# Expert weights packed on the host with the router columns inside, ten experts summed on the tensor engine instead of nine, and a new closing sum for the last batch row

A Trainium2 kernel in raw Bass, reviewed for correctness before it was run.

## The reference

~~~python
import numpy as np
import jax
import jax.numpy as jnp
def _softmax(x, axis=-1):
    return jax.nn.softmax(x, axis=axis)
def _gelu(x):
    return jax.nn.gelu(x, approximate=True)
def _silu(x):
    return jax.nn.silu(x)
def _sigmoid(x):
    return jax.nn.sigmoid(x)
def _layernorm(x, axis=-1, eps=1e-05):
    m = jnp.mean(x, axis=axis, keepdims=True)
    v = jnp.var(x, axis=axis, keepdims=True)
    return (x - m) / jnp.sqrt(v + eps)
def _scatter_add(tgt, idx, src, axis=0):
    return tgt.at[idx].add(src)
def _segment_sum(src, seg, n):
    return jax.ops.segment_sum(src, seg, n)
kernel_name = 'mk_adaln_d1_jaxref_r8_c9245c'
def setup_inputs(seed: int=0):
    np.random.seed(seed)
    _w = jnp.asarray
    def _L0_attn_setup():
        import jax, jax.numpy as jnp
        import numpy as np
        HEAD_NUM = 16
        ROPE_BASE = 10000.0
        def _rotate_half(x):
            x_even = x[..., ::2]
            x_odd = x[..., 1::2]
            return jnp.stack((-x_odd, x_even), axis=-1).reshape(x.shape)
        def _rope_cos_sin(seq_len, head_dim):
            half = head_dim // 2
            inv_freq = 1.0 / ROPE_BASE ** (jnp.arange(half, dtype=jnp.float32) / half)
            t = jnp.arange(seq_len, dtype=jnp.float32)
            freqs = t[:, None] * inv_freq[None, :]
            cos = jnp.repeat(jnp.cos(freqs), 2, axis=-1)
            sin = jnp.repeat(jnp.sin(freqs), 2, axis=-1)
            return (cos, sin)
        key = jax.random.key(seed)
        ks = jax.random.split(key, 9)
        B, S, H = (2, 256, 256)
        std = 1.0 / np.sqrt(H)
        return {'x': jax.random.normal(ks[0], (B, S, H), jnp.float32), 'Wq': jax.random.normal(ks[1], (H, H), jnp.float32) * std, 'bq': jax.random.normal(ks[2], (H,), jnp.float32) * std, 'Wk': jax.random.normal(ks[3], (H, H), jnp.float32) * std, 'bk': jax.random.normal(ks[4], (H,), jnp.float32) * std, 'Wv': jax.random.normal(ks[5], (H, H), jnp.float32) * std, 'bv': jax.random.normal(ks[6], (H,), jnp.float32) * std, 'Wo': jax.random.normal(ks[7], (H, H), jnp.float32) * std, 'bo': jax.random.normal(ks[8], (H,), jnp.float32) * std}
    _L0_attn_in = _L0_attn_setup()
    def _L0_ffn_setup():
        import jax, jax.numpy as jnp
        import numpy as np
        TOP_K = 8
        CAPACITY = 128
        key = jax.random.key(seed)
        k1, k2, k3, k4 = jax.random.split(key, 4)
        B, S, H, E, I = (2, 128, 256, 64, 96)
        hidden_states = jax.random.normal(k1, (B, S, H), dtype=jnp.float32)
        router_weight = jax.random.normal(k2, (E, H), dtype=jnp.float32) * 0.02
        gate_up_proj = jax.random.normal(k3, (E, H, 2 * I), dtype=jnp.float32) * 0.02
        down_proj = jax.random.normal(k4, (E, I, H), dtype=jnp.float32) * 0.02
        return {'hidden_states': hidden_states, 'router_weight': router_weight, 'gate_up_proj': gate_up_proj, 'down_proj': down_proj}
    _L0_ffn_in = _L0_ffn_setup()
    _L0_c = _w((lambda *s: np.random.randn(*s).astype(np.float32) * 0.05)(4, 256))
    _L0_wmod = _w((lambda *s: np.random.randn(*s).astype(np.float32) * 0.05)(256, 6 * 256) * 256 ** (-0.5))
    _d = {'L0_attn_x': _L0_attn_in['x'], 'L0_attn_Wq': _L0_attn_in['Wq'], 'L0_attn_bq': _L0_attn_in['bq'], 'L0_attn_Wk': _L0_attn_in['Wk'], 'L0_attn_bk': _L0_attn_in['bk'], 'L0_attn_Wv': _L0_attn_in['Wv'], 'L0_attn_bv': _L0_attn_in['bv'], 'L0_attn_Wo': _L0_attn_in['Wo'], 'L0_attn_bo': _L0_attn_in['bo'], 'L0_ffn_router_weight': _L0_ffn_in['router_weight'], 'L0_ffn_gate_up_proj': _L0_ffn_in['gate_up_proj'], 'L0_ffn_down_proj': _L0_ffn_in['down_proj'], 'L0_c': _L0_c, 'L0_wmod': _L0_wmod}
    _x0 = _d['L0_attn_x']
    _d['L0_attn_x'] = jax.random.normal(jax.random.fold_in(jax.random.key(seed), 1), (4, 256, 256), dtype=_x0.dtype)
    del _x0
    return _d
def reference(L0_attn_x, L0_attn_Wq, L0_attn_bq, L0_attn_Wk, L0_attn_bk, L0_attn_Wv, L0_attn_bv, L0_attn_Wo, L0_attn_bo, L0_ffn_router_weight, L0_ffn_gate_up_proj, L0_ffn_down_proj, L0_c, L0_wmod):
    def _L0_attn_ref(x, Wq, bq, Wk, bk, Wv, bv, Wo, bo):
        import jax, jax.numpy as jnp
        import numpy as np
        HEAD_NUM = 16
        ROPE_BASE = 10000.0
        def _rotate_half(x):
            x_even = x[..., ::2]
            x_odd = x[..., 1::2]
            return jnp.stack((-x_odd, x_even), axis=-1).reshape(x.shape)
        def _rope_cos_sin(seq_len, head_dim):
            half = head_dim // 2
            inv_freq = 1.0 / ROPE_BASE ** (jnp.arange(half, dtype=jnp.float32) / half)
            t = jnp.arange(seq_len, dtype=jnp.float32)
            freqs = t[:, None] * inv_freq[None, :]
            cos = jnp.repeat(jnp.cos(freqs), 2, axis=-1)
            sin = jnp.repeat(jnp.sin(freqs), 2, axis=-1)
            return (cos, sin)
        B, S, H = x.shape
        nh = HEAD_NUM
        d = H // nh
        scale = jnp.float32(np.sqrt(d))
        def proj(W, b):
            y = x @ W.T + b
            return y.reshape(B, S, nh, d).transpose(0, 2, 1, 3)
        Q = proj(Wq, bq)
        K = proj(Wk, bk)
        V = proj(Wv, bv)
        cos, sin = _rope_cos_sin(S, d)
        Q = Q * cos + _rotate_half(Q) * sin
        K = K * cos + _rotate_half(K) * sin
        scores = jnp.einsum('bhqd,bhkd->bhqk', Q, K) / scale
        causal = jnp.tril(jnp.ones((S, S), dtype=bool))
        scores = jnp.where(causal, scores, jnp.float32(-jnp.inf))
        attn = jax.nn.softmax(scores, axis=-1)
        out = jnp.einsum('bhqk,bhkd->bhqd', attn, V)
        out = out.transpose(0, 2, 1, 3).reshape(B, S, H)
        return out @ Wo.T + bo
    def _L0_ffn_ref(hidden_states, router_weight, gate_up_proj, down_proj):
        import jax, jax.numpy as jnp
        import numpy as np
        TOP_K = 8
        CAPACITY = 128
        B, S, H = hidden_states.shape
        E = router_weight.shape[0]
        K, C = (TOP_K, CAPACITY)
        x = hidden_states.reshape(-1, H)
        logits = x @ router_weight.T
        probs = jax.nn.softmax(logits, axis=-1)
        topw, topi = jax.lax.top_k(probs, K)
        topw = topw / jnp.sum(topw, axis=-1, keepdims=True)
        flat_e = topi.reshape(-1)
        oh = jax.nn.one_hot(flat_e, E, dtype=jnp.int32)
        pos = jnp.take_along_axis(jnp.cumsum(oh, axis=0), flat_e[:, None], axis=1)[:, 0] - 1
        x_rep = jnp.repeat(x, K, axis=0)
        xe = jnp.zeros((E, C, H), x.dtype).at[flat_e, pos].set(x_rep, mode='drop')
        gu = jnp.einsum('ech,ehf->ecf', xe, gate_up_proj)
        g, u = jnp.split(gu, 2, axis=-1)
        h = jax.nn.silu(g) * u
        ye = jnp.einsum('eci,eih->ech', h, down_proj)
        valid = pos < C
        y_flat = jnp.where(valid[:, None], ye[flat_e, jnp.minimum(pos, C - 1)], 0.0)
        y = jnp.sum(y_flat.reshape(-1, K, H) * topw.reshape(-1, K)[..., None], axis=1)
        return y.reshape(B, S, H)
    x = L0_attn_x
    mod = (_silu(L0_c) @ L0_wmod).reshape(L0_c.shape[0], 6, 1, -1)
    sa, ca, ga, sb, cb, gb = (mod[:, 0], mod[:, 1], mod[:, 2], mod[:, 3], mod[:, 4], mod[:, 5])
    ga = (2 * (ga >= 0) - 1) * jnp.maximum(jnp.abs(ga), 0.25)
    gb = (2 * (gb >= 0) - 1) * jnp.maximum(jnp.abs(gb), 0.25)
    h = _layernorm(x, axis=-1) * (1 + ca) + sa
    x = x + ga * _L0_attn_ref(h, L0_attn_Wq, L0_attn_bq, L0_attn_Wk, L0_attn_bk, L0_attn_Wv, L0_attn_bv, L0_attn_Wo, L0_attn_bo)
    h = _layernorm(x, axis=-1) * (1 + cb) + sb
    x = x + gb * _L0_ffn_ref(h, L0_ffn_router_weight, L0_ffn_gate_up_proj, L0_ffn_down_proj)
    return x
_drawn_inputs = setup_inputs
def setup_inputs(seed=0):
    import zlib
    import numpy as np
    out = dict(_drawn_inputs(seed))
    spreads = {}
    factors = {'L0_attn_bq': 8.0,
     'L0_attn_bk': 8.0,
     'L0_attn_bv': 3.63,
     'L0_attn_bo': 3.779,
     'L0_ffn_router_weight': 8.0,
     'L0_ffn_gate_up_proj': 8.0,
     'L0_ffn_down_proj': 8.0}
    for name, (base, spread) in spreads.items():
        noise = np.random.default_rng([zlib.crc32(name.encode()), seed]).standard_normal(out[name].shape)
        drawn = base * np.exp(spread * noise) if base else spread * noise
        out[name] = jnp.asarray(drawn.astype(out[name].dtype))
    for name, factor in factors.items():
        out[name] = (out[name] * factor).astype(out[name].dtype)
    return out
~~~

## The kernel before

This version passed the check below.

Parts that the change does not touch are left out, as marked.

~~~python
import concourse.bass as bass
from concourse import mybir
from contextlib import ExitStack
def adaln_moe_program(nc, x, wqkvT, bias, woT, routerT, gate_up, down, cond, wmod,
                      rope, consts, token_ids, token_row, out):
    FP32, BF16, FP16 = mybir.dt.float32, mybir.dt.bfloat16, mybir.dt.float16
    I32, U32 = mybir.dt.int32, mybir.dt.uint32
    ACT, ALU, AX = mybir.ActivationFunctionType, mybir.AluOpType, mybir.AxisListType
    B, S, H = x.shape
    P = 128
    TPB = S // P
    HC = H // P
    NH = 16
    D = H // NH
    E, _, GU = gate_up.shape
    I = GU // 2
    K = 8
    CAP = 128
    TOK = B * S
    SLOTS = E * CAP
    ROW = H + 4
    NACC = 3
    RING = 16
    NPICK = 9
    ADDED = E - NPICK
    ACCROWS = TOK + CAP
    EW = HC * (GU + 1) + H
    EARLY = 32
    GRP = 8
    SCALE = 1.0 / float(D) ** 0.5
    EPS = 1e-5
    FAR = -3.0e38
    BIGSLOT = 2 * SLOTS
    BEHIND = (6, 7)
    SCATTERED = K * (B * TPB - 1) - len(BEHIND)
    slot_rows = nc.dram_tensor("slot_rows", [SLOTS, ROW], FP32, kind="Internal").ap()
    sums = [nc.dram_tensor(f"sum{a}", [ACCROWS, H], FP32, kind="Internal").ap() for a in range(NACC)]
    mod_dram = nc.dram_tensor("mod_rows", [B, 2 * H], FP32, kind="Internal").ap()
    ctx = ExitStack()
    with ctx:
        def sb(name, shape, dt=FP32):
            return ctx.enter_context(nc.sbuf_tensor(name, shape, dt))
        def sem(name):
            return ctx.enter_context(nc.semaphore(name))
# ... lines 45 to 54 left out
        NXE = 8
        stage = sb("stage", [P, NXE * (ROW + 5) + 2 * HC * CAP + 6 * I + 2 * CAP + 224 + 5 * H])
        def region(whole, at, limit):
            cur = [at]
            def take(shape, dt=FP32, parts=P):
                n = 1
                for d in shape:
# ... lines 62 to 82 left out
        SC = TPB * S - P
# ... lines 84 to 106 left out
        AFTER_PV = 5
        AFTER_O = 8
        AFTER_RESIDUAL = 11
        AFTER_QK = 19
        ANYTIME = 28
# ... lines 112 to 164 left out
        bank = [ctx.enter_context(nc.psum_tensor(f"bank{i}", [P, 512], FP32)) for i in range(8)]
# ... lines 166 to 236 left out
        v_top = sem("top8_ready")
        a_sum = sem("sum8_ready")
        v_sel = sem("picks_ready")
        p_cum = sem("ranks_in_bank")
        v_ones = sem("ones_ready")
        v_rank = sem("ranks_bank_free")
        v_slot = sem("slots_ready")
        g_sent = sem("rows_moved")
        g_free = sem("rows_free")
        g_scat = sem("rows_scattered")
        g_last = [sem(f"last_tile_scattered{k}") for k in range(K)]
        g_prev = {k: sem(f"tile_before_last_scattered{k}") for k in BEHIND}
        g_rcol = sem("early_router_columns")
        v_rcol = sem("late_router_columns")
        xe_ld = [sem(f"slot_rows_loaded{j}") for j in range(NXE)]
        v_meta = sem("meta_copied")
        p_xeT = sem("xeT_in_bank")
        a_xeT = sem("xeT_ready")
        p_gu = sem("gate_up_in_bank")
        a_tg = sem("tanh_gate_ready")
        a_w = sem("gate_weight_ready")
        v_hid = sem("hidden_ready")
        p_hidT = sem("hiddenT_in_bank")
        a_hidT = sem("hiddenT_ready")
        p_ye = sem("expert_out_in_bank")
        v_ye = sem("expert_out_ready")
# ... lines 263 to 274 left out
        part = arena[:, 0:NACC * B * TPB * H].rearrange("p (a b t h) -> p a b t h", a=NACC, b=B, t=TPB)
        late = region(arena, NACC * B * TPB * H, EARLY * EW)
        token_sb = late([TOK], FP16)
        picked = late([NPICK, TOK], BF16)
        token_f = late([NPICK])
        own_ye = late([NPICK, H])
        own_gate = late([NPICK])
        own_high = late([NPICK, H], BF16)
        own_mid = late([NPICK, H], BF16)
        own_low = late([NPICK, H], BF16)
        def sum_of(e):
            return e % NACC
        fold_order = sorted(range(NACC), key=lambda a: max(e for e in range(ADDED) if sum_of(e) == a))
        whole = fold_order[0]
        def adds_before(e, a):
            return sum(1 for n in range(e) if sum_of(n) == a)
        ALL = range(TPB)
        chunks = [(g, 0, 4, 0) for g in range(4)] + [(g, i0, 2, 1) for g in range(4) for i0 in (0, 2)]
        def back_bank(what, alt):
            return bank[{"attT": (6, 3), "o": (7, 1), "h2T": (0, 2), "router": (7, 1)}[what][alt]]
        def probs_last(n):
            return last_probs[:, n % 3, :]
        def tiles(ts):
            return slice(ts[0], ts[-1] + 1)
        def own_rows(b):
            return isinstance(b, int) and b == B - 2
        def rows_of(b):
            return rows2 if own_rows(b) else rows
        def slots_of(b):
            return slot_idx2 if own_rows(b) else slot_idx
        def wait_rows_free(eng, b):
            eng.wait_ge(g_free, (1, 2, 1, 3)[b] if isinstance(b, int) else b + 1)
        def router_column(k, e0, e1):
            c = k * (GU + 1) + GU
            return expert_w[:, e0:e1, c:c + 1]
        def router_entries(k, e0, e1):
            return router_sb[:, k, e0:e1].rearrange("p (e o) -> p e o", o=1)
        r2 = rope2.rearrange("p (t h) -> p t h", t=TPB)
        def rope_part(t, n):
            return (rope1[:, t, n * H:(n + 1) * H].rearrange("p (h o d) -> p h o d", h=NH, o=1)
                    .broadcast_to([P, NH, 2, D]))
        block = ctx.enter_context(nc.Block())
        def linker(eng, chain):
            n = [0]
            def link(ins):
                n[0] += 1
                ins.then_inc(chain, 1)
                eng.wait_ge(chain, n[0])
            def clear():
# ... lines 324 to 327 left out
        def _(sp):
            wm = wmod.rearrange("(k p) n -> p k n", p=P)
            xr = x.rearrange("b (t p) h -> p (b t) h", p=P)
            sp.dma_start(x_sb[:, 0:TPB, :], xr[:, 0:TPB, :]).then_inc(s_x0, 16)
            sp.dma_start(condT[:, 0, :, :], cond).then_inc(s_ct, 16)
            sp.dma_start(wmod_sb[:, :, 0:2 * H], wm[:, :, 0:2 * H]).then_inc(s_m0, 16)
            sp.dma_start(bias_f[:, 0, :], bias).then_inc(s_bias, 16)
            sp.dma_start(cst[:, :], consts).then_inc(s_c, 16)
            sp.dma_start(wqkv_sb, wqkvT.rearrange("(k p) n -> p k n", p=P)).then_inc(s_w, 16)
            sp.dma_start(rope_sb[:, :, :, :], rope.rearrange("(t p) a d -> p t a d", p=P)).then_inc(s_rt, 16)
            sp.dma_start(tok[:, :], token_ids).then_inc(s_rt, 16)
            sp.dma_start(x_sb[:, TPB:, :], xr[:, TPB:, :]).then_inc(s_x, 16)
            sp.wait_ge(g_bias, 1)
            for third in range(3):
                sp.dma_start(bias3[third:third + 1, :].rearrange("c (k n) -> c k n", n=P),
                             bias_p[:, third, :]).then_inc(s_b3, 16)
            sp.dma_start(wmod_sb[:, :, 2 * H:], wm[:, :, 2 * H:]).then_inc(s_m, 16)
            sp.dma_start(wo_sb, woT.rearrange("(k p) n -> p k n", p=P)).then_inc(s_w2, 16)
            sp.dma_start(router_sb[:, :, :], routerT.rearrange("(k p) n -> p k n", p=P)).then_inc(s_w2, 16)
            def load_experts(e0, n, s):
                some = bass.ds(e0, n)
                for k in range(HC):
                    sp.dma_start(expert_w[:, some, k * (GU + 1):k * (GU + 1) + GU],
                                 gate_up[some, k * P:(k + 1) * P, :].rearrange("e p f -> p e f")).then_inc(s, 16)
                sp.dma_start(expert_w[0:I, some, HC * (GU + 1):EW],
                             down[some, :, :].rearrange("e i h -> i e h")).then_inc(s, 16)
            sp.wait_ge(s_zero, 1)
            def fill_slots(n):
                sp.dma_start(slot_rows[n * 1024:(n + 1) * 1024, :].rearrange("(e c) r -> c e r", c=CAP),
                             zero_row[:, None, :].broadcast_to([P, 8, ROW])).then_inc(s_fill, 16)
            for n in range(2):
                fill_slots(n)
            sp.wait_ge(a_mod, 1)
            sp.dma_start(mod_dram.rearrange("b (n p) -> (b n) p", p=P), mod_rows[:, :]).then_inc(s_md, 16)
            sp.wait_ge(s_md, 16)
            sp.dma_start(gaB, mod_dram[None, 0:B - 1, H:2 * H].broadcast_to([P, B - 1, H])).then_inc(s_mb, 16)
            sp.dma_start(last_ga, mod_dram[None, B - 1:B, H:2 * H].broadcast_to([P, 1, H])).then_inc(s_mb, 16)
            sp.dma_start(gbB[:, :, :], mod_dram[None, :, 0:H].broadcast_to([P, B, H])).then_inc(s_mb, 16)
            for n in range(2, 8):
                fill_slots(n)
# ... lines 368 to 404 left out
            for a in fold_order:
                sp.wait_ge(added[a], 16 * adds_before(ADDED, a))
                for b in range(B):
                    sp.dma_start(part[:, a, b, :, :],
                                 sums[a][b * S:(b + 1) * S, :].rearrange("(t p) h -> p t h", p=P)
                                 ).then_inc(sum_ld[a][b], 16)
            for b in range(B):
                sp.wait_ge(v_out, b + 1)
                sp.dma_start(out[b].rearrange("(t p) h -> p t h", p=P), x_sb[:, bass.ts(b, TPB), :]).then_inc(s_out, 16)
            sp.wait_ge(s_out, 16 * B)
        @block.gpsimd
        def _(pool):
# ... lines 417 to 423 left out
            link(nc.gpsimd.tensor_tensor(bias_f[:, 0, :], bias_f[:, 1, :], bias_p[:, 1, :], ALU.subtract))
            nc.gpsimd.tensor_copy(bias_p[:, 2, :], bias_f[:, 0, :]).then_inc(g_bias, 1)
            link(nc.gpsimd.memset(zero_row[:, :], 0.0))
            pool.wait_ge(s_rt, 32)
            nc.gpsimd.tensor_copy(zero_row[:, H + 2:H + 3].bitcast(I32), tok[:, B * TPB:B * TPB + 1]).then_inc(s_zero, 1)
            def fresh_rows(b):
                r = rows_of(b)
# ... lines 431 to 435 left out
            pool.wait_ge(v_xn, 1)
            nc.gpsimd.memset(kz[:, :, :].bitcast(FP32), 0.0)
            pool.wait_ge(s_c, 16)
            nc.gpsimd.tensor_copy(ident16, ident)
            nc.gpsimd.memset(v_aug, 0.0).then_inc(g_zv, 1)
            pool.wait_ge(g_zv, 1)
            nc.gpsimd.memset(v_aug[:, :, :, D:D + 1], 1.0)
            nc.gpsimd.tensor_copy(identb, ident)
            nc.gpsimd.tensor_copy(maskb, cst[:, P:2 * P]).then_inc(g_csts, 1)
            nc.gpsimd.tensor_copy(maskTb, cst[:, 2 * P:3 * P])
            nc.gpsimd.tensor_copy(prefixb, cst[:, 3 * P:4 * P])
            nc.gpsimd.tensor_copy(pickb[:, :, :], cst[:, 4 * P:4 * P + NH, None].broadcast_to([P, NH, P])).then_inc(g_csts, 1)
            pool.wait_ge(s_w2, 32)
            for k in range(HC):
                nc.gpsimd.tensor_copy(router_column(k, 0, EARLY), router_entries(k, 0, EARLY)).then_inc(g_rcol, 1)
            pool.wait_ge(s_fill, 16 * (8 + NACC))
            def beside_last_attention(n):
                c = B - 1
                if n == 1:
                    pool.wait_ge(v_neg, B + 1)
                elif n in (2, 3, 4, 5, 6, 7, 8, 9):
                    pool.wait_ge(p_s2, 12 * c + 3 + n)
                elif n == 10:
                    pool.wait_ge(p_pv, 4 * c + 8)
                elif n == 12:
                    pool.wait_ge(p_attT, B + 1)
                elif n == 14:
# ... lines 463 to 492 left out
            def scatter(b):
# ... lines 494 to 496 left out
                if b < B - 2:
                    pool.wait_ge(v_slot, TPB * (b + 1))
                    nc.gpsimd.tensor_copy(sent_idx[:, b, :, :], idx[:, :, :])
                    nc.gpsimd.tensor_copy(sent[:, b, :, :], src[:, :, :]).then_inc(g_sent, 1)
                    pool.wait_ge(g_sent, b + 1)
                    src, idx = sent[:, b, :, :], sent_idx[:, b, :, :]
                for t in range(TPB):
                    pool.wait_ge(v_slot, TPB * b + t + 1)
                    for k in range(K):
# ... lines 506 to 509 left out
                        pool.indirect_dma_start(
                            slot_rows, bass.IndirectOffsetOnAxis(ap=idx[:, t, k:k + 1], axis=0),
                            src[:, t, :], None, bounds_check=last_slot,
                            oob_is_err=False).then_inc(g_scat, 16)
                        if b < B - 2 and (t, k) == (0, 0):
                            fresh_rows((1, B - 1)[b]).then_inc(g_free, 1)
            def scatter_last(t, k, signal):
                pool.indirect_dma_start(
                    slot_rows, bass.IndirectOffsetOnAxis(ap=slots_of(B - 1)[:, t, k:k + 1], axis=0),
                    rows_of(B - 1)[:, t, :], None, bounds_check=last_slot, oob_is_err=False).then_inc(signal, 16)
            for b in range(B - 1):
                scatter(b)
# ... lines 522 to 533 left out
            def add_expert(e):
# ... lines 535 to 537 left out
                if adds_before(e, a):
                    pool.wait_ge(added[a], 16 * adds_before(e, a))
                    pool.indirect_dma_start(sums[a], where, ye_ring[e % RING], None,
                                            compute_op=ALU.add).then_inc(added[a], 16)
                else:
                    pool.indirect_dma_start(sums[a], where, ye_ring[e % RING], None).then_inc(added[a], 16)
# ... lines 544 to 546 left out
        def _(act):
# ... lines 548 to 557 left out
            def front(it):
                act.wait_ge(p_xnT, it + 1)
                for k in range(HC):
                    nc.scalar.activation(h1T[:, k, :], bank[3][:, k * S:(k + 1) * S], ACT.Identity,
                                         bias=modT[:, k, bass.ts(it, 1)], scale=modT[:, 2 + k, bass.ts(it, 1)]).then_inc(a_h1T, 1)
            def high(it, t):
                act.wait_ge(v_rope, TPB * it + t + 1)
                nc.scalar.activation(q_split[:, t, :, 0:2, :], rope_part(t, 0), ACT.Copy).then_inc(a_hi, 1)
                nc.scalar.activation(k_split[:, t, :, 0::2, :], rope_part(t, 1), ACT.Copy).then_inc(a_hi, 1)
            def softmax(b, it):
                n = 0
                for g in range(4):
                    if g >= 2:
                        act.wait_ge(p_pv, 4 * b + g - 1)
                    for part in range(3):
                        act.wait_ge(p_s2, 12 * b + n + 1)
                        dst = probT[:, g % 2, part * 512:(part + 1) * 512]
                        nc.scalar.activation(dst, bank[4 + n % 3][:, :], ACT.Exp, scale=SCALE).then_inc(a_exp, 1)
                        n += 1
                    if it is not None and g in (1, 2):
# ... lines 578 to 605 left out
            def h2_copy(b, ts, n, alt):
                act.wait_ge(p_h2T, n)
                q = slice(ts[0] * P, (ts[-1] + 1) * P)
                for k in range(HC):
                    src = back_bank("h2T", alt)[:, k * S:(k + 1) * S]
                    nc.scalar.activation(h2T[:, k, q], src[:, q], ACT.Identity, bias=modT2[:, k, bass.ds(b, 1)],
                                         scale=modT2[:, HC + k, bass.ds(b, 1)]).then_inc(a_h2T, 1)
            def rows_copy(b, ts, n, alt):
                act.wait_ge(p_rows, n)
# ... lines 615 to 654 left out
            def last_exp(n):
                if n >= 3:
                    act.wait_ge(p_pv, 4 * (B - 1) + (n - 2 if n < 8 else 5 + (n - 7) // 2))
                act.wait_ge(p_s2, 12 * (B - 1) + n + 1)
                nc.scalar.activation(probs_last(n), bank[1 + n % 2 if n < 4 else 4 + n % 3][:, :], ACT.Exp,
# ... lines 660 to 718 left out
            def expert_steps(i, j, first, last):
# ... lines 720 to 725 left out
                if not (first and j < 1) and not (last and j > 0):
# ... lines 727 to 734 left out
                    nc.scalar.activation(gatew[:, q:q + 1], bank[2 + q % 2][:, GU:GU + 1], ACT.Exp,
                                         bias=meta[:, 0, bass.ds(s - 1, 1)]).then_inc(a_w, 1)
                if not (first and j < 2) and not (last and j > 1):
                    q = (j - 2) % GRP
                    act.wait_ge(p_hidT, s - 1)
                    if not (first and j < 4):
                        act.wait_ge(p_ye, s - 3)
                    nc.scalar.activation(hidT[:, q % 2, :], bank[4 + q % 2][0:I, 0:CAP], ACT.Copy).then_inc(a_hidT, 1)
            for j in range(GRP):
                expert_steps(0, j, True, False)
# ... lines 745 to 765 left out
        def _(pe):
# ... lines 767 to 788 left out
            def mod_transpose():
                pe.wait_ge(v_mod, 1)
                nc.tensor.transpose(bank[7][0:B * 2 * HC, P:2 * P], gates.rearrange("p b n -> p (b n)"),
                                    ident).then_inc(p_modR, 1)
            def front(it):
                if not isinstance(it, int) or it > 0:
# ... lines 795 to 801 left out
            def qkv(it, t, what=(0, 1)):
                pe.wait_ge(a_h1T, HC * (it + 1))
                for n in what:
# ... lines 805 to 807 left out
                    if isinstance(it, int) and it == 0 and t == 0:
                        pe.wait_ge(s_b3, 48)
                    mm(dst, ones3, bias3[:, c0:c1], start=False, stop=True).then_inc((p_qkv, p_v)[n], 1)
            def split_transposes(it, t):
                pe.wait_ge(v_split, TPB * it + t + 1)
# ... lines 813 to 910 left out
            def rows_transposes(ts, alt):
# ... lines 912 to 915 left out
                last.then_inc(p_rows, 1)
            def router(ts, n, alt):
                pe.wait_ge(a_h2T, HC * n)
                for t in ts:
# ... lines 920 to 971 left out
            def last_values(t, g):
                pe.wait_ge(a_exp, 12 * (B - 1) + (g + 1 if t == 0 else 2 * g + 6))
                for kt in range(t + 1):
                    slot = probs_last(g if t == 0 else 4 + 2 * g + kt)
# ... lines 976 to 1046 left out
            qkv(1, 1, (1,))
            pe.wait_ge(s_w2, 32)
            pe.wait_ge(a_mod, 1)
            with pe.Fori(1, B - 1) as it:
# ... lines 1051 to 1071 left out
            out_transposes(B - 1, (1,), 0)
            o_proj((1,), B + 1, 1)
            ranks((0,), B, 0)
            keep_warm(4, bank[4])
            h2_transposes(B - 1, (1,), B + 1, 1)
            router((1,), B + 1, 1)
            rows_transposes((1,), 1)
            ranks((1,), B + 1, 1)
            pe.wait_ge(v_slot, TPB * B)
            keep_warm(14, bank[4])
            pe.wait_ge(g_scat, 16 * SCATTERED)
            keep_warm(3, bank[4])
            pe.wait_ge(g_rcol, HC)
            pe.wait_ge(s_ew, 16 * 3 * (EARLY // GRP + 1))
            def expert_steps(i, j, first, last_):
                s = GRP * i + j
                if not last_:
                    pe.wait_ge(xe_ld[j], 16 * i + 16)
                    if not (first and j < 2):
                        pe.wait_ge(a_xeT, s - 1)
                    for k in range(HC):
                        dst = bank[j % 2][:, k * CAP:(k + 1) * CAP]
                        last = nc.tensor.transpose(dst, xe[:, j, k * P:(k + 1) * P], ident)
                    last.then_inc(p_xeT, 1)
                if not (first and j < 1) and not (last_ and j > 0):
                    q = (j - 1) % GRP
                    pe.wait_ge(a_xeT, s)
# ... lines 1099 to 1105 left out
                if not (first and j < 2) and not (last_ and j > 1):
                    q = (j - 2) % GRP
                    pe.wait_ge(v_hid, s - 1)
                    if not (first and j < 4):
                        pe.wait_ge(a_hidT, s - 3)
                    nc.tensor.transpose(bank[4 + q % 2][0:I, 0:CAP], hid[:, q % 2, :], ident).then_inc(p_hidT, 1)
                if not (first and j < 3):
                    q = (j - 3) % GRP
                    pe.wait_ge(a_hidT, s - 2)
                    if not (first and j < 5):
                        pe.wait_ge(v_ye, s - 4)
                    mm(bank[6 + q % 2][:, 0:H], hidT[:, q % 2, :], expert_w[0:I, s - 3, HC * (GU + 1):EW],
                       start=True, stop=True).then_inc(p_ye, 1)
            for j in range(GRP):
                expert_steps(0, j, True, False)
            with pe.Fori(1, EARLY // GRP) as i:
                for j in range(GRP):
                    expert_steps(i, j, False, False)
            pe.wait_ge(v_rcol, HC)
            for n in range(4):
                pe.wait_ge(s_lw[n], 16 * 3)
            pe.wait_ge(s_lw[4], 16 * 3 * (AFTER_RESIDUAL - AFTER_O))
            with pe.Fori(EARLY // GRP, E // GRP) as i:
                for j in range(GRP):
                    expert_steps(i, j, False, False)
            for j in range(3):
                expert_steps(E // GRP, j, False, True)
            pe.wait_ge(v_pick, NPICK)
            pe.wait_ge(a_xeT, E)
            pe.wait_ge(v_hid, E)
            for b in range(B):
                for t in range(TPB):
                    dst = bank[b][:, t * H:(t + 1) * H]
                    of = b * S + t * P
                    for n in range(NPICK):
                        if (b, t) == (0, 0):
                            pe.wait_ge(v_low, n + 1)
                        for y in (own_high, own_mid, own_low):
                            last = mm(dst, picked[:, n, of:of + P], y[:, n, :], start=n == 0 and y is own_high,
                                      stop=n == NPICK - 1 and y is own_low)
                last.then_inc(p_late, 1)
        @block.vector
        def _(dve):
            link, clear = linker(dve, vch)
            V = nc.vector
            V.memset(onesb, 1.0).then_inc(v_ones, 1)
            dve.wait_ge(a_tanh, 1)
            link(V.scalar_tensor_tensor(condT[:, 2, :, :], condT[:, 1, :, :], 1.0, condT[:, 0, :, :], ALU.add, ALU.mult))
            V.tensor_scalar(condT[:, 3, :, :], condT[:, 2, :, :], 0.5, None, ALU.mult).then_inc(v_silu, 1)
            def statistics(n0, n1):
                for n in range(n0, n1):
                    link(V.bn_stats(stats[:, n, :], x_sb[:, n, :]))
                for n in range(n0, n1):
                    link(V.bn_aggr(mv1[:, n, :], stats[:, n, :]))
                V.tensor_scalar(rs1[:, 0, n0:n1], mv1[:, n0:n1, 1], EPS, None, ALU.add).then_inc(v_var1, 1)
            def refine(rs):
                link(V.scalar_tensor_tensor(rs[:, 1, :], rs[:, 2, :], -0.5, rs[:, 2, :], ALU.mult, ALU.mult))
# ... lines 1163 to 1168 left out
            def modulation_front():
                dve.wait_ge(p_modT, 1)
                modv = bank[4][:, 0:4 * B].rearrange("p (n b) -> p n b", b=B)
                link(V.tensor_copy(modT[:, 0:2, :], modv[:, 0:2, :]))
                V.tensor_scalar(modT[:, 2:4, :], modv[:, 2:4, :], 1.0, None, ALU.add).then_inc(v_modT, 1)
            def modulation_columns():
                dve.wait_ge(p_mod, 2)
# ... lines 1176 to 1183 left out
                V.scalar_tensor_tensor(g, mod_t[:, 1, :, :], 0.25, mod_t[:, 0, :, :], ALU.max,
                                       ALU.mult).then_inc(v_mod, 1)
            def normalise(it):
                for t in range(TPB):
# ... lines 1188 to 1194 left out
            def rope_tile(it, t):
# ... lines 1196 to 1204 left out
                for o in range(2):
                    link(V.tensor_tensor(r2[:, :, :, o], pairs[:, :, :, 1 - o],
                                         sin[:, None, :, o].broadcast_to([P, heads, D // 2]), ALU.mult))
                V.tensor_tensor(rope1[:, t, :], rope1[:, t, :], rope2, ALU.add).then_inc(v_rope, 1)
                dve.wait_ge(v_rope, TPB * it + t + 1)
            def low(it, t):
# ... lines 1211 to 1227 left out
            def split_maxima(it, ts=range(TPB)):
                dve.wait_ge(v_max, 12 * it + (12 if ts[-1] else 4))
                a = slice(ts[0], ts[-1] + 1)
                link(V.tensor_scalar(negr[:, a, :], rmax[:, a, :], -1.0, None, ALU.mult))
                link(V.tensor_copy(neg2[:, a, 0, :], negr[:, a, :]))
                V.tensor_tensor(neg2[:, a, 1, :], negr[:, a, :], neg2[:, a, 0, :], ALU.subtract).then_inc(v_neg, 1)
            def attention_out(b, ts, banks):
                for t in ts:
# ... lines 1236 to 1239 left out
                    V.tensor_tensor(dst, src[:, :, 0:D].rearrange("p (par m) d -> p par m d", par=2),
                                    rden[:, t, :].rearrange("p (par m o) -> p par m o", par=2, o=1).broadcast_to([P, 2, NH // 2, D]),
                                    ALU.mult).then_inc(v_att, 1)
            def residual(b, ts, n, alt):
                dve.wait_ge(p_o, n)
# ... lines 1245 to 1252 left out
                for t in ts:
                    link(V.bn_aggr(mv2[:, t, :], stats[:, t, :]))
                V.tensor_scalar(rs2[:, 0, for_all], mv2[:, for_all, 1], EPS, None, ALU.add).then_inc(v_x2, 1)
            def finish_rstd(ts, n):
                a = tiles(ts)
                dve.wait_ge(a_rs2, n)
                refine(rs2[:, :, a])
                V.scalar_tensor_tensor(rs2[:, 1, a], mv2[:, a, 0], -1.0, rs2[:, 3, a], ALU.mult, ALU.mult).then_inc(v_nm, 1)
            def picks(b, ts, n, alt):
                a = tiles(ts)
# ... lines 1263 to 1276 left out
                last.then_inc(v_sel, 1)
                V.tensor_scalar(rows_of(b)[:, a, H:H + 1], top8[:, a, 0:1], -1.0, None, ALU.mult).then_inc(v_top, 1)
                dve.wait_ge(v_sel, n)
                if ts == (0,):
# ... lines 1281 to 1283 left out
            def slots(b, ts, n, alt):
# ... lines 1285 to 1289 left out
                link(V.scalar_tensor_tensor(code[:, 0, a, :], rank, -1.0, code[:, 1, a, :], ALU.mult, ALU.add))
                V.scalar_tensor_tensor(code[:, 0, a, :], rank, float(CAP), code[:, 0, a, :], ALU.is_le, ALU.mult).then_inc(v_rank, 1)
                dve.wait_ge(v_rank, n + 1)
                if len(ts) == TPB:
# ... lines 1294 to 1296 left out
                for t in ts:
                    V.tensor_scalar(slots_of(b)[:, t, :], code8[:, t, :], -1.0, float(BIGSLOT), ALU.mult, ALU.add).then_inc(v_slot, 1)
            def n_chain():
                return chain_count[0]
# ... lines 1301 to 1331 left out
            dve.wait_ge(a_stat, 2)
            V.tensor_scalar(rs1[:, 0, 2 * TPB:], mv1[:, 2 * TPB:, 1], EPS, None, ALU.add).then_inc(v_var1, 1)
            maxima(0, 4, 12)
            split_maxima(0)
# ... lines 1336 to 1369 left out
            clear()
            one_round(B - 1, False)
            clear()
            attention_out(B - 1, (0,), (1, 5))
            residual(B - 1, (0,), B, 0)
            finish_rstd((0,), B)
            attention_out(B - 1, (1,), (1, 5))
            picks(B - 1, (0,), B, 0)
            slots(B - 1, (0,), B, 0)
            residual(B - 1, (1,), B + 1, 1)
            finish_rstd((1,), B + 1)
            picks(B - 1, (1,), B + 1, 1)
            slots(B - 1, (1,), B + 1, 1)
            for k in range(HC):
                V.tensor_copy(router_column(k, EARLY, E), router_entries(k, EARLY, E)).then_inc(v_rcol, 1)
            def expert_steps(s):
                j, first, last_ = s % GRP, s < GRP, s >= E
                own = s - 3 >= ADDED
                if not last_:
                    dve.wait_ge(xe_ld[j], 16 * (s // GRP) + 16)
                    V.tensor_copy(meta[:, 0:3, s:s + 1],
                                  xe[:, j, H:H + 3].rearrange("p (c o) -> p c o", o=1)).then_inc(v_meta, 1)
                if not (first and j < 1) and not (last_ and j > 0):
                    q = (j - 1) % GRP
                    gu = bank[2 + q % 2]
                    dve.wait_ge(a_w, s)
                    if not (first and j < 3):
                        dve.wait_ge(p_hidT, s - 2)
                    link(V.scalar_tensor_tensor(hid0[:, q % 2, :], tanhg[:, q % 2, :], 1.0, gu[:, 0:I], ALU.add, ALU.mult))
                    V.scalar_tensor_tensor(hid[:, q % 2, :], hid0[:, q % 2, :], 0.5, gu[:, I:GU],
                                           ALU.mult, ALU.mult).then_inc(v_hid, 1)
                if not (first and j < 3) and not own:
                    q = (j - 3) % GRP
# ... lines 1403 to 1407 left out
                    V.tensor_scalar(ye_ring[(s - 3) % RING], bank[6 + q % 2][:, 0:H], gatew[:, q:q + 1],
                                    meta[:, 1, s - 3:s - 2],
                                    ALU.mult, ALU.mult).then_inc(v_ye, 1)
            def pick_tokens(e):
                n, j = e - ADDED, e % GRP
# ... lines 1413 to 1417 left out
            def gate_of_own(e):
                n, q = e - ADDED, e % GRP
                dve.wait_ge(a_w, e + 1)
                V.tensor_tensor(own_gate[:, n:n + 1], gatew[:, q:q + 1], meta[:, 1, e:e + 1], ALU.mult).then_inc(v_gate, 1)
            def rest_of_high(e):
                n, q = e - ADDED, e % GRP
                dve.wait_ge(a_high, n + 1)
                V.scalar_tensor_tensor(own_ye[:, n, :], bank[6 + q % 2][:, 0:H], own_gate[:, n:n + 1], own_high[:, n, :],
                                       ALU.mult, ALU.subtract).then_inc(v_ye, 1)
            def rest_of_mid(e):
                n = e - ADDED
                dve.wait_ge(a_mid, n + 1)
                V.tensor_tensor(own_low[:, n, :], own_ye[:, n, :], own_mid[:, n, :], ALU.subtract).then_inc(v_low, 1)
            def add_sum(b, a):
                dve.wait_ge(sum_ld[a][b], 16)
                return V.tensor_tensor(part[:, whole, b, :, :], part[:, whole, b, :, :], part[:, a, b, :, :], ALU.add)
            def add_late(b):
                dve.wait_ge(p_late, b + 1)
                return V.tensor_tensor(part[:, whole, b, :, :], part[:, whole, b, :, :],
                                       bank[b][:, :].rearrange("p (t h) -> p t h", t=TPB), ALU.add)
            def gated(b):
                s0 = part[:, whole, b, :, :]
                ts = slice(TPB * b, TPB * b + TPB)
                link(V.tensor_tensor(s0, s0, gbB[:, b:b + 1, :].broadcast_to([P, TPB, H]), ALU.mult))
                return V.tensor_tensor(x_sb[:, ts, :], x_sb[:, ts, :], s0, ALU.add)
            for s in range(E + 4):
                if s < E and s % RING == 0:
                    clear()
                if s < E + 3:
                    expert_steps(s)
                if ADDED <= s - 1 < E:
                    gate_of_own(s - 1)
                if ADDED <= s - 3 < E:
                    rest_of_high(s - 3)
                if ADDED <= s - 4 < E:
                    rest_of_mid(s - 4)
                if ADDED <= s + 5 < E:
                    pick_tokens(s + 5)
            for b in range(B):
                dve.wait_ge(sum_ld[whole][b], 16)
                if b < 2:
                    link(add_late(b))
            for a in fold_order[1:-1]:
                for b in range(B):
                    link(add_sum(b, a))
            for b in range(B):
                link(add_sum(b, fold_order[-1]))
                if b >= 2:
                    link(add_late(b))
                gated(b).then_inc(v_out, 1)
def kernel(**inputs):
    import numpy as np
    import concourse.bacc as bacc
    from concourse.bass_utils import run_bass_kernel_spmd
    a = {n.removeprefix("L0_"): np.asarray(v) for n, v in inputs.items()}
    f32 = np.float32
    B, S, H = a["attn_x"].shape
    D, P, E, CAP = 16, 128, a["ffn_router_weight"].shape[0], 128
    half = D // 2
    inv = (1.0 / np.float32(10000.0) ** (np.arange(half, dtype=f32) / f32(half))).astype(f32)
    ang = np.arange(S, dtype=f32)[:, None] * inv[None, :]
    cos = np.repeat(np.cos(ang), 2, axis=-1)
    sin = np.repeat(np.sin(ang), 2, axis=-1)
    sin[:, 0::2] *= -1
    rope = np.stack([cos, sin], 1).astype(f32)
    r = np.arange(P)
    consts = np.concatenate([
        np.eye(P),
        np.where(r[None, :] <= r[:, None], 0.0, -1e30),
        np.where(r[None, :] >= r[:, None], 0.0, -1e30),
        r[:, None] <= r[None, :],
        (r[:, None] % 16 == np.arange(16)[None, :]) & (r[:, None] < 32),
        np.broadcast_to(2 * E * CAP + 1 - CAP * np.arange(E), (P, E)),
    ], 1).astype(f32)
    token_ids = (r[:, None] + P * np.arange(B * S // P + 1)[None, :]).astype(np.int32)
    arrays = {
        "x": a["attn_x"],
        "wqkvT": np.ascontiguousarray(np.concatenate([a["attn_Wq"], a["attn_Wk"], a["attn_Wv"]], 0).T),
        "bias": np.concatenate([a["attn_bq"], a["attn_bk"], a["attn_bv"], a["attn_bo"]]).reshape(-1, P),
        "woT": np.ascontiguousarray(a["attn_Wo"].T),
        "routerT": np.ascontiguousarray(a["ffn_router_weight"].T),
        "gate_up": a["ffn_gate_up_proj"],
        "down": a["ffn_down_proj"],
        "cond": np.ascontiguousarray(a["c"].T.reshape(H // P, P, B).transpose(1, 0, 2)),
        "wmod": a["wmod"],
        "rope": rope,
        "consts": consts,
        "token_ids": token_ids,
        "token_row": np.arange(B * S).astype(np.float16)[None, :],
    }
    nc = bacc.Bacc("TRN2", target_bir_lowering=False, num_devices=1)
    args = [nc.dram_tensor(f"in_{n}", v.shape, mybir.dt.from_np(v.dtype), kind="ExternalInput").ap()
            for n, v in arrays.items()]
    args.append(nc.dram_tensor("out_y", (B, S, H), mybir.dt.float32, kind="ExternalOutput").ap())
    adaln_moe_program(nc, *args)
    got = run_bass_kernel_spmd(nc, [{f"in_{n}": v for n, v in arrays.items()}], core_ids=[0])
    return got.results[0]["out_y"]
~~~

## The change

The host now lays each expert's gate/up weights, router column and down projection out as one contiguous `[P, E, EW]` array. A group of experts then arrives in a single long-row DMA, and the on-chip copies of router columns go away. One more expert (`NPICK = 10`) is combined through selection matmuls instead of scatter-add DMAs. For the last batch row, the remaining partial sums are added in PSUM by identity matmuls, so the vector engine has a shorter tail before the final store.

~~~diff
--- before.py
+++ after.py
@@ -1,8 +1,8 @@
 import concourse.bass as bass
 from concourse import mybir
 from contextlib import ExitStack
-def adaln_moe_program(nc, x, wqkvT, bias, woT, routerT, gate_up, down, cond, wmod,
+def adaln_moe_program(nc, x, wqkvT, bias, woT, routerT, weights, cond, wmod,
                       rope, consts, token_ids, token_row, out):
     FP32, BF16, FP16 = mybir.dt.float32, mybir.dt.bfloat16, mybir.dt.float16
     I32, U32 = mybir.dt.int32, mybir.dt.uint32
     ACT, ALU, AX = mybir.ActivationFunctionType, mybir.AluOpType, mybir.AxisListType
@@ -11,21 +11,21 @@
     TPB = S // P
     HC = H // P
     NH = 16
     D = H // NH
-    E, _, GU = gate_up.shape
+    _, E, EW = weights.shape
+    GU = (EW - H) // HC - 1
     I = GU // 2
     K = 8
     CAP = 128
     TOK = B * S
     SLOTS = E * CAP
     ROW = H + 4
     NACC = 3
     RING = 16
-    NPICK = 9
+    NPICK = 10
     ADDED = E - NPICK
     ACCROWS = TOK + CAP
-    EW = HC * (GU + 1) + H
     EARLY = 32
     GRP = 8
     SCALE = 1.0 / float(D) ** 0.5
     EPS = 1e-5
@@ -245,10 +245,8 @@
         g_free = sem("rows_free")
         g_scat = sem("rows_scattered")
         g_last = [sem(f"last_tile_scattered{k}") for k in range(K)]
         g_prev = {k: sem(f"tile_before_last_scattered{k}") for k in BEHIND}
-        g_rcol = sem("early_router_columns")
-        v_rcol = sem("late_router_columns")
         xe_ld = [sem(f"slot_rows_loaded{j}") for j in range(NXE)]
         v_meta = sem("meta_copied")
         p_xeT = sem("xeT_in_bank")
         a_xeT = sem("xeT_ready")
@@ -285,8 +283,10 @@
         def sum_of(e):
             return e % NACC
         fold_order = sorted(range(NACC), key=lambda a: max(e for e in range(ADDED) if sum_of(e) == a))
         whole = fold_order[0]
+        def late_bank(b, t):
+            return bank[b + t][:, 0:H] if b == B - 1 else bank[b][:, t * H:(t + 1) * H]
         def adds_before(e, a):
             return sum(1 for n in range(e) if sum_of(n) == a)
         ALL = range(TPB)
         chunks = [(g, 0, 4, 0) for g in range(4)] + [(g, i0, 2, 1) for g in range(4) for i0 in (0, 2)]
@@ -303,13 +303,8 @@
         def slots_of(b):
             return slot_idx2 if own_rows(b) else slot_idx
         def wait_rows_free(eng, b):
             eng.wait_ge(g_free, (1, 2, 1, 3)[b] if isinstance(b, int) else b + 1)
-        def router_column(k, e0, e1):
-            c = k * (GU + 1) + GU
-            return expert_w[:, e0:e1, c:c + 1]
-        def router_entries(k, e0, e1):
-            return router_sb[:, k, e0:e1].rearrange("p (e o) -> p e o", o=1)
         r2 = rope2.rearrange("p (t h) -> p t h", t=TPB)
         def rope_part(t, n):
             return (rope1[:, t, n * H:(n + 1) * H].rearrange("p (h o d) -> p h o d", h=NH, o=1)
                     .broadcast_to([P, NH, 2, D]))
@@ -344,14 +339,10 @@
             sp.dma_start(wmod_sb[:, :, 2 * H:], wm[:, :, 2 * H:]).then_inc(s_m, 16)
             sp.dma_start(wo_sb, woT.rearrange("(k p) n -> p k n", p=P)).then_inc(s_w2, 16)
             sp.dma_start(router_sb[:, :, :], routerT.rearrange("(k p) n -> p k n", p=P)).then_inc(s_w2, 16)
             def load_experts(e0, n, s):
-                some = bass.ds(e0, n)
-                for k in range(HC):
-                    sp.dma_start(expert_w[:, some, k * (GU + 1):k * (GU + 1) + GU],
-                                 gate_up[some, k * P:(k + 1) * P, :].rearrange("e p f -> p e f")).then_inc(s, 16)
-                sp.dma_start(expert_w[0:I, some, HC * (GU + 1):EW],
-                             down[some, :, :].rearrange("e i h -> i e h")).then_inc(s, 16)
+                sp.dma_start(arena[:, e0 * EW:(e0 + n) * EW],
+                             weights.rearrange("p e w -> p (e w)")[:, e0 * EW:(e0 + n) * EW]).then_inc(s, 16)
             sp.wait_ge(s_zero, 1)
             def fill_slots(n):
                 sp.dma_start(slot_rows[n * 1024:(n + 1) * 1024, :].rearrange("(e c) r -> c e r", c=CAP),
                              zero_row[:, None, :].broadcast_to([P, 8, ROW])).then_inc(s_fill, 16)
@@ -444,11 +435,8 @@
             nc.gpsimd.tensor_copy(maskb, cst[:, P:2 * P]).then_inc(g_csts, 1)
             nc.gpsimd.tensor_copy(maskTb, cst[:, 2 * P:3 * P])
             nc.gpsimd.tensor_copy(prefixb, cst[:, 3 * P:4 * P])
             nc.gpsimd.tensor_copy(pickb[:, :, :], cst[:, 4 * P:4 * P + NH, None].broadcast_to([P, NH, P])).then_inc(g_csts, 1)
-            pool.wait_ge(s_w2, 32)
-            for k in range(HC):
-                nc.gpsimd.tensor_copy(router_column(k, 0, EARLY), router_entries(k, 0, EARLY)).then_inc(g_rcol, 1)
             pool.wait_ge(s_fill, 16 * (8 + NACC))
             def beside_last_attention(n):
                 c = B - 1
                 if n == 1:
@@ -1080,10 +1068,9 @@
             pe.wait_ge(v_slot, TPB * B)
             keep_warm(14, bank[4])
             pe.wait_ge(g_scat, 16 * SCATTERED)
             keep_warm(3, bank[4])
-            pe.wait_ge(g_rcol, HC)
-            pe.wait_ge(s_ew, 16 * 3 * (EARLY // GRP + 1))
+            pe.wait_ge(s_ew, 16 * (EARLY // GRP + 1))
             def expert_steps(i, j, first, last_):
                 s = GRP * i + j
                 if not last_:
                     pe.wait_ge(xe_ld[j], 16 * i + 16)
@@ -1120,12 +1107,11 @@
                 expert_steps(0, j, True, False)
             with pe.Fori(1, EARLY // GRP) as i:
                 for j in range(GRP):
                     expert_steps(i, j, False, False)
-            pe.wait_ge(v_rcol, HC)
             for n in range(4):
-                pe.wait_ge(s_lw[n], 16 * 3)
-            pe.wait_ge(s_lw[4], 16 * 3 * (AFTER_RESIDUAL - AFTER_O))
+                pe.wait_ge(s_lw[n], 16)
+            pe.wait_ge(s_lw[4], 16 * (AFTER_RESIDUAL - AFTER_O))
             with pe.Fori(EARLY // GRP, E // GRP) as i:
                 for j in range(GRP):
                     expert_steps(i, j, False, False)
             for j in range(3):
@@ -1133,17 +1119,24 @@
             pe.wait_ge(v_pick, NPICK)
             pe.wait_ge(a_xeT, E)
             pe.wait_ge(v_hid, E)
             for b in range(B):
+                if b == B - 1:
+                    pe.wait_ge(a_hidT, E)
                 for t in range(TPB):
-                    dst = bank[b][:, t * H:(t + 1) * H]
+                    dst = late_bank(b, t)
                     of = b * S + t * P
                     for n in range(NPICK):
                         if (b, t) == (0, 0):
                             pe.wait_ge(v_low, n + 1)
                         for y in (own_high, own_mid, own_low):
                             last = mm(dst, picked[:, n, of:of + P], y[:, n, :], start=n == 0 and y is own_high,
-                                      stop=n == NPICK - 1 and y is own_low)
+                                      stop=b < B - 1 and n == NPICK - 1 and y is own_low)
+                if b == B - 1:
+                    for a in fold_order[1:]:
+                        pe.wait_ge(sum_ld[a][b], 16)
+                        for t in range(TPB):
+                            last = mm(late_bank(b, t), ident, part[:, a, b, t, :], start=False, stop=a == fold_order[-1])
                 last.then_inc(p_late, 1)
         @block.vector
         def _(dve):
             link, clear = linker(dve, vch)
@@ -1379,10 +1372,8 @@
             residual(B - 1, (1,), B + 1, 1)
             finish_rstd((1,), B + 1)
             picks(B - 1, (1,), B + 1, 1)
             slots(B - 1, (1,), B + 1, 1)
-            for k in range(HC):
-                V.tensor_copy(router_column(k, EARLY, E), router_entries(k, EARLY, E)).then_inc(v_rcol, 1)
             def expert_steps(s):
                 j, first, last_ = s % GRP, s < GRP, s >= E
                 own = s - 3 >= ADDED
                 if not last_:
@@ -1452,20 +1443,26 @@
                 if ADDED <= s - 4 < E:
                     rest_of_mid(s - 4)
                 if ADDED <= s + 5 < E:
                     pick_tokens(s + 5)
+            def gated_late():
+                dve.wait_ge(p_late, B)
+                for t in range(TPB):
+                    link(V.tensor_tensor(part[:, whole, B - 1, t, :], late_bank(B - 1, t), gbB[:, B - 1, :], ALU.mult))
+                ts = slice(TPB * (B - 1), TPB * B)
+                return V.tensor_tensor(x_sb[:, ts, :], x_sb[:, ts, :], part[:, whole, B - 1, :, :], ALU.add)
             for b in range(B):
                 dve.wait_ge(sum_ld[whole][b], 16)
                 if b < 2:
                     link(add_late(b))
-            for a in fold_order[1:-1]:
-                for b in range(B):
-                    link(add_sum(b, a))
-            for b in range(B):
-                link(add_sum(b, fold_order[-1]))
-                if b >= 2:
-                    link(add_late(b))
+            link(gated(B - 1))
+            for b in range(B - 1):
+                link(add_sum(b, fold_order[1]))
+            link(add_late(B - 2))
+            for b in range(B - 1):
+                link(add_sum(b, fold_order[2]))
                 gated(b).then_inc(v_out, 1)
+            gated_late().then_inc(v_out, 1)
 def kernel(**inputs):
     import numpy as np
     import concourse.bacc as bacc
     from concourse.bass_utils import run_bass_kernel_spmd
@@ -1489,16 +1486,23 @@
         (r[:, None] % 16 == np.arange(16)[None, :]) & (r[:, None] < 32),
         np.broadcast_to(2 * E * CAP + 1 - CAP * np.arange(E), (P, E)),
     ], 1).astype(f32)
     token_ids = (r[:, None] + P * np.arange(B * S // P + 1)[None, :]).astype(np.int32)
+    gate_up, down, router = a["ffn_gate_up_proj"], a["ffn_down_proj"], a["ffn_router_weight"]
+    I, GU = down.shape[1], gate_up.shape[2]
+    weights = np.zeros((P, E, H // P * (GU + 1) + H), f32)
+    for k in range(H // P):
+        at = k * (GU + 1)
+        weights[:, :, at:at + GU] = gate_up[:, k * P:(k + 1) * P, :].transpose(1, 0, 2)
+        weights[:, :, at + GU] = router[:, k * P:(k + 1) * P].T
+    weights[0:I, :, H // P * (GU + 1):] = down.transpose(1, 0, 2)
     arrays = {
         "x": a["attn_x"],
         "wqkvT": np.ascontiguousarray(np.concatenate([a["attn_Wq"], a["attn_Wk"], a["attn_Wv"]], 0).T),
         "bias": np.concatenate([a["attn_bq"], a["attn_bk"], a["attn_bv"], a["attn_bo"]]).reshape(-1, P),
         "woT": np.ascontiguousarray(a["attn_Wo"].T),
         "routerT": np.ascontiguousarray(a["ffn_router_weight"].T),
-        "gate_up": a["ffn_gate_up_proj"],
-        "down": a["ffn_down_proj"],
+        "weights": weights,
         "cond": np.ascontiguousarray(a["c"].T.reshape(H // P, P, B).transpose(1, 0, 2)),
         "wmod": a["wmod"],
         "rope": rope,
         "consts": consts,
~~~

## The check

The check is the build for the chip, then a run in the instruction-level simulator with its race detector on. The run must end, and the outputs must be finite and agree with the reference within bounds. The ways it can end:

A. it passes
B. a data race: two accesses to the same memory (SBUF, PSUM or DRAM) that nothing orders, a PSUM bank conflict among them
C. a semaphore race: a wait that different increments can meet, or an increment or clear that is not ordered with a wait and can change what the wait sees
D. deadlock or hang: instructions wait on each other for ever, whether the build finds the cycle, the simulator stops, or the run times out
E. NaN or inf turns up in an output or on the way
F. wrong values: finite, but they differ from the reference by more than the check allows
G. a read of memory that was never written or still holds another tile's data, or an access out of bounds
H. the build refuses the kernel: no space, an operand or instruction that the hardware rules do not allow, or a check of the builder such as low-precision accumulation
I. the chip stops the program with an error

## The review, before the run

**Packed layout.** `EW` is 2·193+256 = 642, so `GU = (EW - H) // HC - 1` gives 192 and `I` is 96. The host writes gate/up at `at:at+GU`, the router at `at + GU`, and down at 386 onward on partitions 0..95. These are the columns that `expert_w` is sliced by. The `arrays` order matches the new signature. A load of 8 experts has 5136 fp32 contiguous per partition, far from any descriptor limit.

**DMA counts.** `load_experts` goes from three DMAs per call to one. The waits shrink by the same factor: `s_ew` 240 to 80, `s_lw[0..3]` 48 to 16, `s_lw[4]` 144 to 48. Each remains the full total of the same calls, so no partial count can satisfy it. An unseen wait that still carried the factor 3 would hang. Only PE reads these weights, and both of its wait sites were changed.

**Newly written bytes.** The load now also covers the router columns and partitions 96..127 of the down columns. An overlaid attention buffer starts at partition 0 and spans neighbouring columns, so the old loads already collided with it. The unchanged SP waits therefore still cover it. The removed Pool wait on `s_w2` guarded only the router copy; PE keeps its own.

**Late region with `NPICK` = 10.** It starts at 6144. It adds 512 (token_sb), 5120 (picked), 10, 2560, 10 and 3·1280, ending at 18196 of 20544. The first pick comes at s = 49, after PE has left the early experts, and V learns that through `a_w`. Expert 54's `xe` slot 6 is refilled for expert 62, which follows V's meta copy of 54 at s = 54; the pick was at s = 49. Its `gatew` column is rewritten only after `hid` work later than `gate_of_own(54)`. Its high part falls at step 57, inside the final group of eight (56 on), where the ACT stream must already be unrolled.

**Accumulators.** `ADDED` = 54 gives 18 adds each. `fold_order` becomes [0, 1, 2] and `whole` 0, all derived from constants.

**PSUM for the last row.** `late_bank` gives bank 3 and bank 4.
- Bank 3's last readers are covered by `pe.wait_ge(v_hid, E)`, because V waits on `a_w` before `hid`.
- Bank 4's reader is ACT's `hidT` copy, covered by the new `pe.wait_ge(a_hidT, E)`; the count reaches 64.
- Both groups stay open together. The Trainium skill's PSUM page says a start clears written-bits over a whole bank, so sharing one bank would lose the first tile's sum. Separate banks avoid that.
- The identity matmuls use `start=False` on bits already set and close with `stop=a == fold_order[-1]` for both tiles.
- `ident` and `part` are both fp32 and the moving width is 256. Multiplying by one adds no meaningful error.

**Reads of `part` by PE.** Each is behind `pe.wait_ge(sum_ld[a][b], 16)`, and V no longer touches those slices.

**Closing V sequence.** `link(gated(B - 1))` finishes its read of the `whole` slice before `gated_late` overwrites it. Row 3 receives gb·whole, then gb·(late + other two sums), each term once. Rows 0..2 receive `add_late`, both `add_sum` calls and `gated` once. `v_out` rises in order 0, 1, 2, 3, as SP expects.

**Deadlock.** PE blocks on `sum_ld` only after posting `p_late` 1..3. SP's sum loads depend on Pool's adds, not on V's tail. `p_late` reaches 4, so `gated_late` proceeds.

**Uninitialised reads.** `weights` starts from `np.zeros`, so the padding is finite and nothing reads it.

**Least trust.** The two-bank accumulation in PE's closing loop, together with unseen code that might assume nine picks or three DMAs per load. The visible uses are all parametric and agree.

A 86%, B 4%, C 1%, D 4%, E 1%, F 2%, G 1%, H 1%, I 0%.
Forecast: A.

## The result

The version passed the check. It also gave the right result on a Trainium2 chip.

## Why

**Load counts.** `load_experts` now issues one DMA per call instead of three. PE's waits shrink by the same factor:
- `s_ew`: 240 to 80.
- `s_lw[0..3]`: 48 to 16.
- `s_lw[4]`: 144 to 48.

The calls of `load_experts` lie in left-out lines that the change does not touch, so each wait still covers the same calls as before. With the old factor of 3 left in one place, PE would wait for increments that no DMA sends (not run).

**Router columns.** The host writes them at `at + GU`, and the kernel recovers `GU = (EW - H) // HC - 1` = (642 − 256) // 2 − 1 = 192. They now arrive in the same DMA as the gate/up weights. The waits on `s_ew` and `s_lw` therefore replace `g_rcol` and `v_rcol`.

**Larger late region.** With ten picks it ends at word 18196 of 20544, inside the weights of expert 28. V's first pick comes after `expert_steps(49)`, which waits for `a_w` to reach 49. By then PE has issued the gate/up matmul of expert 48, far past its last use of expert 31 at its step 34.

**Accumulators.** `ADDED` = 54 gives 18 adds per sum and `fold_order` = [0, 1, 2]. The waits are computed from the same functions, so they follow.

**Two open groups for the last row.** For `b == B - 1` the late matmuls of both tiles run first, and the identity matmuls add to both afterwards. `late_bank` puts the tiles in banks 3 and 4. In the old layout both were halves of bank 3. The Trainium skill's "PSUM — Partial Sum Buffer" says a first matmul clears the written-bits of its whole bank. Tile 1's start would then have cleared tile 0's bits, and the identity matmul would have overwritten tile 0's ten-expert sum (not run). Rows 0 to 2 can share a bank because tile 0 is finished before tile 1 starts.

**Reuse of banks 3 and 4.** Bank 3's readers end before `v_hid` reaches 64, since V's `hid` work waits on `a_w`. Bank 4's reader is ACT's `hidT` copy. PE already waits for `a_hidT` at 64 in its last trailing step (s = 66, `pe.wait_ge(a_hidT, s - 2)`). The added `pe.wait_ge(a_hidT, E)` states the condition again at the point of reuse.

**One increment for two banks.** `last.then_inc(p_late, 1)` sits on the final identity matmul only. The skill's "TensorE: Matmul & The Clock Gate" says matmuls finish in program order, so it also covers bank 3.

**V's tail.** Row 3 gets gb·sum0 from `gated(B - 1)`, then gb·(late + sum1 + sum2) from `gated_late`, so each term appears once. The outer `link` orders the first update of `x_sb`, and its read of the `whole` slice, before `gated_late` reuses both. That first call signals only the chain and not `v_out`. Had it raised `v_out`, SP would have stored row 0 too early (not run). The new order changes only the rounding.

**No cycle.** In PE's order, `p_late` 1 to 3 come before its waits on `sum_ld`. In SP's order, the sum loads come before its waits on `v_out`, and they depend on Pool's adds.

**Not settled.** The left-out lines hold the calls of `load_experts` and the waits before them, the helper `mm` and ACT's last trips. The pass shows that they agree with the new code, but not how. No run removes a single wait, so which of them are necessary is not shown. The numerical margin and any gain in time are not shown either.

## On a chip

A simulator pass does not by itself show that engine timings on silicon never put two engines on one PSUM bank and quadrant together; the skill's PSUM page says the chip does not arbitrate such a collision but reports an error and can return wrong data. Here the visible semaphore waits order the reuse of banks 3 and 4, and the one reported Trainium2 run gave the right result. How results vary over repeated chip runs is not shown.

## The review in hindsight

The forecast was right. The deciding step was pairing "Both groups stay open together" with "Separate banks avoid that": it checked the new accumulation order against the bank-wide clearing of written-bits. The matched counts, "240 to 80", closed the likeliest hang.

One omission is small. The review says, rightly, that bank 4's reader is "covered by the new `pe.wait_ge(a_hidT, E)`". PE's trailing step at s = 66 already waits for `a_hidT` at 64, so that line adds no new order.

It also left out why one `p_late` increment is enough for two banks; that rests on matmuls completing in program order. The claim that "the old loads already collided with" any overlaid attention buffer was an inference about buffers it could not see. The race detector's clean run supports its conclusion of safety, not that particular reason.

## What to carry to other kernels

When several DMAs are merged into one, recount every wait on their semaphores and check that each still names the full total of the loads it covers. When an accumulation group is kept open for later terms, check that no other group starts in the same PSUM bank and quadrants before it closes, because that start clears the first group's written-bits. When a count such as the number of picks changes, recompute the overlaid region's end and the first write into it against the last read of what lies beneath.
